# A change to a kernel

A Trainium2 kernel in raw Bass. Each change is traced through the code before it is run; then its result is given, and at the end why.

## The inputs

From the reference program:

~~~python
kernel_name = 'mk_decoder_preln_d1_seqx_r2_9cd521'
~~~

The reference program's inputs, by name, type and shape:

~~~text
x: float32 [2, 2048, 512]
ctx_1024: float32 [2, 77, 512]
mask_BxS2_ik0: int32 [2, 77]
L0_attn_Wq: float32 [1024, 512]
L0_attn_Wk: float32 [1024, 512]
L0_attn_Wv: float32 [1024, 512]
L0_attn_Wo: float32 [512, 1024]
L0_attn_rel_bias: float32 [32, 16]
L0_xattn_Wq: float32 [512, 512]
L0_xattn_bq: float32 [512]
L0_xattn_Wk: float32 [512, 512]
L0_xattn_bk: float32 [512]
L0_xattn_Wv: float32 [512, 512]
L0_xattn_bv: float32 [512]
L0_xattn_Wo: float32 [512, 512]
L0_xattn_bo: float32 [512]
L0_ffn_routing_token: float32 [512]
L0_ffn_gamma_light: float32 [512]
L0_ffn_w1_light: float32 [512, 256]
L0_ffn_b1_light: float32 [256]
L0_ffn_w2_light: float32 [256, 512]
L0_ffn_b2_light: float32 [512]
L0_ffn_gamma_heavy: float32 [512]
L0_ffn_w1_heavy: float32 [512, 2048]
L0_ffn_b1_heavy: float32 [2048]
L0_ffn_w2_heavy: float32 [2048, 512]
L0_ffn_b2_heavy: float32 [512]
~~~

## The kernel

This version passes the check below. Parts that the changes do not touch are left out, as marked.

~~~python
from contextlib import ExitStack
import concourse.bass as bass
from concourse import mybir
F32 = mybir.dt.float32
F32R = mybir.dt.float32r
I32 = mybir.dt.int32
U32 = mybir.dt.uint32
ALU = mybir.AluOpType
ACT = mybir.ActivationFunctionType
AX = mybir.AxisListType
P = 128
NB, S, D = 2, 2048, 512
H, DK = 16, 64
INNER = H * DK
KT = D // P
NT = S // P
BUCKETS, MAX_DIST = 32, 128
EPS = 1e-5
NH = NB * H
QW = 1024
QBLK = S // QW
# ... lines 22 to 24 left out
NEAR = 3 * P
# ... lines 26 to 28 left out
BLOCKS = S // 512
LOOKBACK = 2 * P
def near_columns(step):
    qb, kt = divmod(step, NT)
    first = (kt - 1) * P
    a = max(first, qb * QW, 0)
    b = min(first + NEAR, (qb + 1) * QW)
    return (a - qb * QW, b - qb * QW, a - first) if a < b else None
def segments(step):
    qb, kt = divmod(step, NT)
    near = near_columns(step)
    if near is None:
        return [(0, QW, "after" if kt * P < qb * QW else "before")]
    a, b, _ = near
    parts = [(0, a, "before"), (b, QW, "after"), (a, b, "near")]
    return [p for p in parts if p[0] < p[1]]
NEAR_STEPS = [s for s in range(STEPS) if near_columns(s)]
N_NEAR = len(NEAR_STEPS)
PROJ_GROUPS = {4 * tb + 1 + i: (tb, i) for tb in range(BLOCKS) for i in range(3)}
# ... lines 48 to 58 stand in the diff
        return 0, NT - 1 - LAST_MAX + g
    return 1, g - FIRST_MAX
def attention(nc, io, scr):
    with ExitStack() as c:
        def sb(name, shape, dt=F32):
            return c.enter_context(nc.sbuf_tensor(name, shape, dt))
# ... lines 65 to 67 left out
        xn_lo = sb("xn_lo", [P, KT, S], F32R)
        stacks = sb("stacks", [P, 2, 4, S], F32R)
        QA, KA, QB, KX = range(4)
        first_keys = sb("first_keys", [P, 2, LOOKBACK], F32R)
# ... lines 72 to 78 stand in the diff
        near_bias = sb("near_bias", [P, 2, NEAR])
        near_s = sb("near_s", [P, 2, NEAR])
        far_bias = sb("far_bias", [P, 2, 4])
# ... lines 82 to 85 left out
        sums = sb("sums", [P, 512])
        stats = sb("stats", [P, 2, 6])
        moments = sb("moments", [P, 2, 2])
        rstd = sb("rstd", [P, 2, 2])
        expo = sb("expo", [P, 1])
        ident = sb("ident", [P, P])
# ... lines 92 to 99 stand in the diff
        x_in = c_q[:, 0:2 * D].rearrange("p (a d) -> p a d", d=D)
        xn = c_q[:, 2 * D:4 * D].rearrange("p (a d) -> p a d", d=D)
        v_out = c_k[:, :].rearrange("p (a n) -> p a n", n=INNER)
        bucket = c_d[0:BUCKETS, 0:RT]
        rtab = c_d[0:H, RT:2 * RT]
        wv_in = probs[:, :, :].rearrange("p a (b n) -> p (a b) n", n=1024)
        wv_hi = stacks[:, 1, 0:2, :].rearrange("p a (b n) -> p (a b) n", n=1024)
        wv_lo = stacks[:, 0, 0:2, :].rearrange("p a (b n) -> p (a b) n", n=1024)
        ps = c.enter_context(nc.psum_tensor("ps", [P, 8, 512], F32))
        SC, PV, PB, MX = 0, 4, 5, 6
# ... lines 110 to 117 stand in the diff
        s["xn_stored"] = tuple(sem(f"a_xn_stored_{q}") for q in range(NT // 4))
        s["xn_ready"] = tuple(sem(f"a_xn_ready_{q}") for q in range(BLOCKS))
        block = c.enter_context(nc.Block())
# ... lines 121 to 126 stand in the diff
        def heads(engine, head):
            head(-2, -1, 0)
            head(-1, -1, 1)
            head(0, 0, 0)
            with engine.Fori(0, NH // 2 - 2) as j:
                head(j * 2 + 1, j, 1)
                head(j * 2 + 2, j + 1, 0)
            for n in range(NH - 3, NH):
                head(n, n // 2, n % 2)
        def parts(n):
            inside = not isinstance(n, int)
            carry = inside or n > 0
            own = inside or n >= 0
            nxt = inside or -1 <= n < NH - 1
            prep = inside or n < NH - 2
            return carry, own, nxt, prep
        def has_max(n, g):
            _, own, nxt, _ = parts(n)
            return own if g <= LAST_MAX else nxt
        @block.gpsimd
        def _(pool):
            pool.memset(ones[:], 1.0)
            pool.memset(expo[:], -0.5)
            pool.memset(ident[:], 0.0).then_inc(s["zeros"], 1)
            for side in range(2):
                pool.memset(stacks[0:64, side, QB, :].bitcast(F32), 0.0)
                pool.memset(first_keys[0:64, side, :].bitcast(F32), 0.0).then_inc(s["zeros"], 1)
            pool.wait_ge(s["zeros"], 3)
# ... lines 155 to 163 left out
            def head(n, k, side):
                carry, own, nxt, prep = parts(n)
                if prep:
                    pool.wait_ge(s["w_hi"], n + 3)
                    pool.tensor_tensor(w_lo[:], w_in[:], w_hi[:].bitcast(F32), ALU.subtract).then_inc(s["w_split"], 1)
                if not own:
                    return
                for st in range(STEPS):
# ... lines 172 to 174 left out
                    pool.wait_ge(s["exped"], n * STEPS + st + 1)
                    pr = probs[:, st % PT_RING, :]
                    if kt == 1:
                        past(pool, s["sum_out"], 2 * n + qb - 1)
                        pool.tensor_tensor(acc[:, qb, :], probs[:, (st - 1) % PT_RING, :], pr, ALU.add).then_inc(s["summed"], 2)
                    else:
                        pool.wait_ge(s["summed"], n * STEPS + st)
                        pool.tensor_tensor(acc[:, qb, :], acc[:, qb, :], pr, ALU.add).then_inc(s["summed"], 1)
            heads(pool, head)
        @block.sync
        def _(sp):
# ... lines 186 to 190 left out
            for n in s["xn_stored"] + s["vstored"]:
                sp.sem_inc(n, 1)
            def store_rows(group):
                cols = slice(group * 512, (group + 1) * 512)
                sp.wait_ge(s["xlo"], group * 4 + 4)
                sp.dma_start(scr["xn"][0][:, :, cols], xn_hi[:, :, cols].bitcast(F32)).then_inc(s["xn_stored"][group], 16)
                sp.dma_start(scr["xn"][1][:, :, cols], xn_lo[:, :, cols].bitcast(F32)).then_inc(s["xn_stored"][group], 16)
# ... lines 198 to 208 left out
            sp.dma_start(scr["rtab"], rtab).then_inc(s["bias_stored"], 16)
            sp.dma_start(scr["rconst"], rconst[:]).then_inc(s["bias_stored"], 16)
            sp.wait_ge(s["bias_stored"], 32)
            sp.dma_start(scr["near"], bass.AP(scr["rtab_h"], P - 1, [[RT, H], [-1, P], [1, NEAR]])).then_inc(s["near_tab"], 16)
            norms(1, 0)
            sp.wait_ge(s["near_tab"], 16)
            for side in range(2):
                sp.wait_ge(s["vstored"][side], NB * 16 * NT // 2 + 1)
            for q in range(BLOCKS):
# ... lines 218 to 225 stand in the diff
                    cols = slice(tb * 512, (tb + 1) * 512)
                    sp.wait_ge(s["k_hi"], 4 * m + tb + 1)
                    sp.wait_ge(s["step_lo"], 4 * m + tb + 1)
                    sp.dma_start(stacks[:, side, KX, cols].bitcast(F32), c_k[:, cols]).then_inc(s["fill_max"], 16)
                    sp.dma_start(stacks[:, side, QA, cols].bitcast(F32), c_q[:, cols]).then_inc(s["fill_max"], 16)
                for tb in range(BLOCKS):
                    cols = slice(tb * 512, (tb + 1) * 512)
                    own = slice(LOOKBACK + tb * 512, LOOKBACK + (tb + 1) * 512)
                    for half in range(2):
# ... lines 235 to 240 stand in the diff
                    q0 = qb * QW + half * 512
                    sp.dma_start(scr_ctx[n, :, q0:q0 + 512], ctx_out[64 * half:64 * half + 64, :]).then_inc(s["ctx_stored"], 16)
            def xn_block(tb, reload):
                if reload:
                    cols = slice(tb * 512, (tb + 1) * 512)
                    sp.wait_ge(s["proj"], 4 * H - BLOCKS + tb + 1)
                    sp.dma_start(xn_hi[:, :, cols].bitcast(F32), scr["xn"][0][:, :, cols]).then_inc(s["xn_ready"][tb], 16)
                    sp.dma_start(xn_lo[:, :, cols].bitcast(F32), scr["xn"][1][:, :, cols]).then_inc(s["xn_ready"][tb], 16)
                else:
                    sp.sem_inc(s["xn_ready"][tb], 32)
            def head(n, side, h_next=None, h_weights=None, reload=False):
                carry, own, nxt, prep = parts(n)
                if nxt:
                    fill(n + 1, 1 - side)
                    past(sp, s["pved"], n * STEPS)
                    sp.dma_start(v_head[:, 1 - side, :, :], scr_v[n + 1]).then_inc(s["v_in"][1 - side], 16)
                    sp.dma_start(near_bias[:, 1 - side, :], scr["near"][h_next]).then_inc(s["near_in"][1 - side], 16)
                    sp.dma_start(far_bias[:, 1 - side, :], scr["rconst"][h_next].partition_broadcast(P)).then_inc(s["far_in"][1 - side], 16)
                if h_weights is not None:
                    sp.wait_ge(s["w_split"], n + 3)
                    sp.dma_start(w_in[:], io["wqk"][h_weights]).then_inc(s["w_in"], 16)
                    xn_block(0, reload)
                if own:
                    guard(n, side, 1)
# ... lines 265 to 276 stand in the diff
            head(-2, 0, None, 1)
            head(-1, 1, 0, 2)
            head(0, 0, 1, 3)
            with sp.Fori(0, H // 2 - 2) as j:
# ... lines 281 to 283 left out
            head(H - 3, 1, H - 2, 0, reload=True)
            head(H - 2, 0, H - 1, 1)
            head(H - 1, 1, 0, 2)
            with sp.Fori(0, H // 2 - 2) as j:
                n = j * 2 + H
                head(n, 0, j * 2 + 1, j * 2 + 3)
                head(n + 1, 1, j * 2 + 2, j * 2 + 4)
            head(NH - 4, 0, H - 3, H - 1)
# ... lines 292 to 297 stand in the diff
        def _(pe):
            pe.wait_ge(s["consts_in"], 48)
            pe.matmul(ps[0:H, MX, :], rb_in[:], bucket, start=True, stop=True).then_inc(s["bias_mm"], 1)
# ... lines 301 to 304 left out
            with pe.Fori(0, NB) as b:
                def turn(t):
# ... lines 307 to 310 left out
                    for k in range(KT):
                        mm = pe.transpose(ps[:, t % 2, k * P:(k + 1) * P], xn[:, t % 2, k * P:(k + 1) * P], ident[:])
# ... lines 313 to 327 left out
                for t in range(NT + 1):
                    if t < NT:
                        turn(t)
                    if t >= 1:
# ... lines 332 to 347 stand in the diff
                for a in range(PIECE * piece, PIECE * (piece + 1)):
                    kk, wi, xi = TERMS[a]
                    mm = pe.matmul(ps[:, PB, :], w[wi][:, kk, :], xs[xi][:, kk, tb * 512:(tb + 1) * 512],
                                   start=a == 0, stop=a == len(TERMS) - 1)
                if piece == 2:
                    mm.then_inc(s["proj"], 1)
            def max_half(n, side, g, pair, i):
                late, qt = max_tile(g)
                m, mside = (n + 1, 1 - side) if late else (n, side)
                if i == 0:
                    if late and g == FIRST_MAX and pair == 0:
                        pe.wait_ge(s["fill_max"], FILLS_MAX * (m + 1))
                    past(pe, s["max_done"], NT * 2 * m + 2 * qt + pair)
# ... lines 361 to 363 left out
                if i == 1:
                    mm.then_inc(s["maxed"], 1)
            def score(side, st, half, kind):
# ... lines 367 to 375 left out
            def row_tiles(n, side, g, which, own, base):
# ... lines 377 to 381 left out
                if base and which == 1:
                    mm.then_inc(s["scored"], 1)
            def value(n, k, side, st):
# ... lines 385 to 387 left out
                if kt == 0:
                    past(pe, s["ctx_raw"], 2 * n + qb)
                for half in range(2):
                    mm = pe.matmul(ps[64 * half:64 * half + 64, PV, :], v_head[:, side, kt, :],
# ... lines 392 to 398 stand in the diff
            def head(n, k, side):
                carry, own, nxt, prep = parts(n)
                for g in range(GROUPS):
                    start = g % HALF_GROUPS == 0
                    if own:
                        past(pe, s["exped"], n * STEPS + 2 * g - 1)
                        if g == 0:
                            pe.wait_ge(s["fill_score"], FILLS_SCORE * (n + 1))
                        if start:
                            pe.wait_ge(s["neg_in"], 16 * (2 * n + g // HALF_GROUPS + 1))
                    row_tiles(n, side, g, 0, own, own and not start)
                    for which in range(2):
                        if not own:
                            continue
                        if which == 1:
                            past(pe, s["exped"], n * STEPS + 2 * g)
                        st = 2 * g + which
                        if start:
                            for half in range(2):
                                score(side, st, half, "first")
                        for half in range(2):
                            mm = score(side, st, half, "high")
                        if start or which == 0:
# ... lines 422 to 436 stand in the diff
                        value(n, k, side, 2 * g - 1)
                    elif carry and g == 0:
                        value(n - 1, None, 1 - side, STEPS - 2)
                        value(n - 1, None, 1 - side, STEPS - 1)
                    if g in SUM_GROUPS:
# ... lines 442 to 456 stand in the diff
            act.copy(rtab, ps[0:H, MX, :]).then_inc(s["bias_table"], 1)
            act.wait_ge(s["wv_in"], 16)
            act.copy(wv_hi, wv_in).then_inc(s["wv_hi"], 1)
            with act.Fori(0, NB) as b:
                def hi(t):
# ... lines 462 to 465 left out
                    act.copy(xn_hi[:, :, t * P:(t + 1) * P], ps[:, t % 2, :].rearrange("p (k n) -> p k n", k=KT)).then_inc(s["xhi"], 1)
                def vout(t):
                    g = b * NT + t
                    act.wait_ge(s["vstored"][t % 2], b * (8 * NT) + 16 * (t // 2) + 1)
                    for half in range(2):
                        act.wait_ge(s["vps"], 2 * g + half + 1)
                        act.copy(v_out[:, t % 2, half * 512:(half + 1) * 512], ps[:, 2 + (2 * t + half) % 4, :]).then_inc(s["vout"], 1)
                def store(t):
                    act.wait_ge(s["vout"], (b * NT + t) * 2 + 2)
                    act.dma_start(scr["v"][1 - b, :, :, t, :].rearrange("h p e -> p h e"),
# ... lines 476 to 480 left out
                        vout(t - 1)
                        store(t - 1)
            def split_w(m):
# ... lines 484 to 501 stand in the diff
                act.copy(sums[:], ps[:, PB, :]).then_inc(s["sum_out"], 1)
            def values_out(n, qb):
                act.wait_ge(s["pved"], n * STEPS + NT * (qb + 1))
                past(act, s["ctx_stored"], 32 * (2 * n + qb))
                act.copy(ctx_out[:], ps[:, PV, :]).then_inc(s["ctx_raw"], 1)
            def exp(n, k, side, st):
                act.wait_ge(s["scored"], n * STEPS + st + 1)
                if st == 0:
                    act.wait_ge(s["far_in"][side], k * 16 + 16)
                past(act, s["pved"], n * STEPS + st - PT_RING + 1)
                past(act, s["summed"], n * STEPS + st - PT_RING + 1)
                sc = ps[:, SC + 2 * (st % 2):SC + 2 * (st % 2) + 2, :].rearrange("p a n -> p (a n)")
                if st in NEAR_STEPS:
                    act.wait_ge(s["biased"], n * N_NEAR + NEAR_STEPS.index(st) + 1)
                for a, z, which in segments(st):
                    if which == "near":
                        ins = act.activation(probs[:, st % PT_RING, a:z], near_s[:, st % 2, 0:z - a], ACT.Exp)
                    else:
                        bias = {"before": far_bias[:, side, 1:2], "after": far_bias[:, side, 0:1]}[which]
                        ins = act.activation(probs[:, st % PT_RING, a:z], sc[:, a:z], ACT.Exp, bias=bias)
                ins.then_inc(s["exped"], 1)
# ... lines 523 to 534 stand in the diff
                            step_hi(n + 2, tb)
                        if tb == BLOCKS - 1 and nxt:
# ... lines 537 to 542 stand in the diff
                        values_out(n, 0)
                    if g in SUM_GROUPS:
                        qb = SUM_GROUPS[g]
                        if own if qb == 0 else carry:
                            sums_out(n if qb == 0 else n - 1, qb)
            heads(act, head)
            values_out(NH - 1, 1)
            sums_out(NH - 1, 1)
        @block.vector
        def _(dve):
# ... lines 553 to 557 left out
            dve.tensor_tensor(wv_lo, wv_in, wv_hi.bitcast(F32), ALU.subtract).then_inc(s["wv_lo"], 1)
            with dve.Fori(0, NB) as b:
                def stat(t):
# ... lines 561 to 564 left out
                    dve.sem_inc(s["held"], 1)
# ... lines 566 to 568 left out
                def norm(t):
# ... lines 570 to 573 left out
                    dve.tensor_scalar(xn[:, t % 2, :], x_in[:, t % 2, :], moments[:, t % 2, 0:1], rstd[:, t % 2, 1:2],
                                      ALU.subtract, ALU.mult).then_inc(s["xn"], 1)
                def lo(t):
                    g = b * NT + t
                    dve.wait_ge(s["xhi"], g + 1)
                    dve.tensor_tensor(xn_lo[:, :, t * P:(t + 1) * P], ps[:, t % 2, :].rearrange("p (k n) -> p k n", k=KT),
                                      xn_hi[:, :, t * P:(t + 1) * P].bitcast(F32), ALU.subtract).then_inc(s["xlo"], 1)
# ... lines 581 to 590 left out
            dve.memset(c_d[64:128, 0:LOOKBACK], 0.0).then_inc(s["lead"], 1)
            dve.wait_ge(s["lead"], 1)
            def largest(n, side, g, pair):
# ... lines 594 to 596 left out
                dve.wait_ge(s["maxed"], at + 1)
                dve.tensor_reduce(maxes[:, qt, pair:pair + 1], ps[:, MX:MX + 2, :], AX.XY, ALU.max).then_inc(s["max_done"], 1)
            def guards(m, k, side, half):
                q = slice(half * 8, half * 8 + 8)
                dve.wait_ge(s["max_done"], NT * 2 * m + NT * (half + 1))
                dve.tensor_reduce(max_q[:, q], maxes[:, q, :], AX.X, ALU.max).then_inc(s["neg1"], 1)
# ... lines 603 to 612 stand in the diff
                a, z, j0 = near_columns(st)
                dve.wait_ge(s["scored"], n * STEPS + st + 1)
                if st == 0:
# ... lines 616 to 679 stand in the diff
    return [x for v in s.values() for x in (v if isinstance(v, tuple) else (v,))]
TB = 4
NTILES = NB * NT
# ... lines 683 to 690 left out
def middle(nc, io, scr, out):
    with ExitStack() as c:
        def sb(name, shape, dt=F32):
            return c.enter_context(nc.sbuf_tensor("m_" + name, shape, dt))
# ... lines 695 to 713 left out
        ctx = sb("ctx", [P, 2, INNER // P, P])
# ... lines 715 to 733 left out
        ident = sb("ident", [P, P])
        ps = c.enter_context(nc.psum_tensor("m_ps", [P, 8, 512], F32))
# ... lines 736 to 766 left out
        def _(sp):
# ... lines 768 to 770 left out
            sp.dma_start(mask_i[:], io["mask"].partition_broadcast(P)).then_inc(s["weights_kv"], 16)
            sp.dma_start(bv[:], io["bv"].partition_broadcast(CL)).then_inc(s["weights_kv"], 16)
            for t in range(2):
                sp.dma_start(ctx[:, t, :, :], scr_ctx[0, t]).then_inc(s["ctx_in"][t], 16)
# ... lines 775 to 777 left out
            for dst, name in ROWS_1:
                sp.dma_start(dst[:], io[name].partition_broadcast(P)).then_inc(s["weights_1"], 16)
            for dst, name in LOADS_2:
                sp.dma_start(dst[:], io[name]).then_inc(s["weights_2"], 16)
            for dst, name in ROWS_2:
                sp.dma_start(dst[:], io[name].partition_broadcast(P)).then_inc(s["weights_2"], 16)
            def iteration(j, a, here, last=False):
                side = a % 2
                if here(0) and not last:
                    sp.wait_ge(s["ctx_lo"], j + 1)
                    sp.dma_start(ctx[:, side, :, :], scr_ctx[(j + 2) // NT, (j + 2) % NT]).then_inc(s["ctx_in"][side], 16)
                if here(2):
                    sp.wait_ge(s["r3"], j - 1)
                    sp.dma_start(scr_r3[j - 2], r3[:, side, :]).then_inc(s["r3_stored"][side], 16)
                    if a == 1:
                        sp.dma_start(scr["s"][(j - 5) // TB], sdot[:]).then_inc(s["s_stored"], 16)
# ... lines 794 to 811 left out
        def _(pool):
            pool.memset(expo[:], -0.5)
            pool.memset(k2[:], 0.0).then_inc(s["zero"], 1)
            pool.memset(ident[:], 0.0).then_inc(s["zero"], 1)
# ... lines 816 to 827 left out
            def iteration(j, a, here):
                if here(0):
                    pool.wait_ge(s["ctx_hi"], j + 1)
                    pool.tensor_tensor(ctx_lo[:, a % 2, :, :], ctx[:, a % 2, :, :], ctx_hi[:, a % 2, :, :].bitcast(F32), ALU.subtract).then_inc(s["ctx_lo"], 1)
                if a == 2 and here(2):
                    pool.wait_ge(s["v2"], NB)
                    if known(j - 2):
                        pool.wait_ge(s["o2mm"], j - 2)
                        pool.sem_inc(s["held_pool"], 1)
# ... lines 837 to 967 left out
        def _(act):
# ... lines 969 to 978 left out
            act.copy(wo_hi[:], wo[:]).then_inc(s["wo_hi"], 1)
            def iteration(j, a, here):
                if here(0):
# ... lines 982 to 984 left out
                    act.copy(ctx_hi[:, a % 2, :, :], ctx[:, a % 2, :, :]).then_inc(s["ctx_hi"], 1)
                if here(2):
                    for m in range(CM):
# ... lines 988 to 990 left out
                        act.copy(pt[:, HPT * m:HPT * (m + 1), :], ps[0:CL, TP + m % 2, :].rearrange("p (k n) -> p k n", n=P)).then_inc(s["pt"], 1)
# ... lines 992 to 1030 left out
        def _(dve):
# ... lines 1032 to 1044 left out
                dve.sem_inc(s["held"], 1)
# ... lines 1046 to 1048 left out
            def iteration(j, a, here):
# ... lines 1050 to 1077 left out
                if here(2):
# ... lines 1079 to 1103 left out
                    dve.tensor_scalar(r3[:, a % 2, :], xn3[:, a % 2, :], sq[:, 1:2], float(D) ** 0.5, ALU.mult, ALU.mult).then_inc(s["r3"], 1)
# ... lines 1105 to 1121 left out
def routed(nc, io, scr, out, index):
    with ExitStack() as c:
        def sb(name, shape, dt=F32):
            return c.enter_context(nc.sbuf_tensor("r_" + name, shape, dt))
# ... lines 1126 to 1143 left out
        rows = sb("rows", [P, S])
# ... lines 1145 to 1147 left out
        own = sb("own", [P, P])
        edge_own, edge = sb("edge_own", [P, NB]), sb("edge", [P, NB])
        over, tie, pick = (sb(n, [P, NB, NT]) for n in ("over", "tie", "pick"))
        run, place, zeros = (sb(n, [P, NB, NT]) for n in ("run", "place", "zeros"))
# ... lines 1152 to 1160 left out
        ident, ones = sb("ident", [P, P]), sb("ones", [P, P])
        ps = c.enter_context(nc.psum_tensor("r_ps", [P, 8, 512], F32))
# ... lines 1163 to 1172 left out
        def spread(ap):
            return ap.unsqueeze(2).to_broadcast([P, NB, NT])
        @block.sync
        def _(sp):
            for b in range(NB):
                sp.dma_start(s_max[:, b, 0:NT].rearrange("p (q t) -> p q t", t=TB),
                             scr["s"].rearrange("(b q) p t -> b p q t", b=NB)[b]).then_inc(s["s_in"], 16)
            for dst, name in LOADS:
                sp.dma_start(dst[:], io[name]).then_inc(s["weights"], 16)
            for dst, name in ROWS:
                sp.dma_start(dst[:], io[name].partition_broadcast(P)).then_inc(s["weights"], 16)
        @block.gpsimd
        def _(pool):
            pool.memset(ones[:], 1.0)
            pool.memset(zeros[:], 0.0)
            pool.memset(ident[:], 0.0).then_inc(s["zero"], 1)
# ... lines 1189 to 1193 left out
            for b in range(NB):
                pool.wait_ge(s["index"], b + 1)
                for t in range(HT):
                    pool.indirect_dma_start(r3[:, b, t, :], None, scr["r3"], bass.IndirectOffsetOnAxis(index[b][t][:, 0:1], 0)).then_inc(s["gathered"][b], 16)
# ... lines 1198 to 1205 left out
        def _(pe):
# ... lines 1207 to 1218 left out
            for lv in range(LEVELS):
                pe.wait_ge(s["en"], lv + 1)
                pe.matmul(ps[:, 0, 0:1], own[:], enough[:], start=True, stop=True).then_inc(s["en_mm"], 1)
# ... lines 1222 to 1269 left out
        def _(act):
# ... lines 1271 to 1280 left out
            act.copy(rows[:], ps[:, 4:8, :].rearrange("p a n -> p (a n)")).then_inc(s["bcr"], 1)
            act.wait_ge(s["weights"], N_LOADS)
            for b in range(NB):
                for t in range(HT):
                    act.wait_ge(s["tr"], HT * b + t + 1)
                    act.copy(turned[:, :, t * P:(t + 1) * P], ps[:, t % 2, :].rearrange("p (k n) -> p k n", k=KT)).then_inc(s["trt"], 1)
# ... lines 1287 to 1290 left out
        def _(dve):
# ... lines 1292 to 1301 left out
            with dve.Fori(0, N_ITERS // UNROLL) as r:
                for i in (r * UNROLL + u for u in range(UNROLL)):
                    dve.tensor_tensor(low[:], s_max[:], neg_a[:].unsqueeze(2).to_broadcast([P, NB, NT + 1]), ALU.min).then_inc(s["low"], 1)
                    dve.wait_ge(s["low"], i + 1)
                    dve.tensor_tensor(dif[:], low[:, :, 0:NT], spread(low[:, :, NT]), ALU.subtract).then_inc(s["dif"], 1)
# ... lines 1307 to 1309 left out
                    dve.scalar_tensor_tensor(neg_a[:], logs[:], ROUTE_EPS, low[:, :, NT], ALU.mult, ALU.add).then_inc(s["neg_a"], 1)
                    dve.wait_ge(s["neg_a"], i + 1)
                dve.sem_inc(s["m3"], 1)
            dve.tensor_tensor(low[:, :, 0:NT], s_max[:, :, 0:NT], spread(neg_a[:]), ALU.subtract).then_inc(s["kept"], 1)
# ... lines 1314 to 1319 left out
            dve.tensor_tensor(score[:], ex[:], kept[:], ALU.mult).then_inc(s["score"], 1)
            dve.wait_ge(s["score"], 1)
            dve.tensor_scalar(weight[:], score[:], -1.0, 1.0, ALU.mult, ALU.add).then_inc(s["w"], 1)
# ... lines 1323 to 1327 left out
            for lv in range(LEVELS):
# ... lines 1329 to 1338 left out
                dve.tensor_scalar(found[:], ps[:, 0, 0:1], 1.0, -1.0, ALU.mult, ALU.add).then_inc(s["f1"], 1)
# ... lines 1340 to 1344 left out
            for b in range(NB):
                first = slice(b * P // NB, b * P // NB + 1)
# ... lines 1347 to 1352 left out
            dve.tensor_tensor(tie[:], score[:], spread(edge[:]), ALU.is_equal).then_inc(s["over"], 1)
# ... lines 1354 to 1360 left out
            dve.tensor_tensor(place[:], run[:], tot(2), ALU.subtract).then_inc(s["r2"], 1)
# ... lines 1362 to 1364 left out
            dve.tensor_tensor(place[:], run[:], spread(need[:]), ALU.add).then_inc(s["r3s"], 1)
# ... lines 1366 to 1368 left out
            dve.tensor_tensor(place[:], run[:], tie[:], ALU.mult).then_inc(s["r3s"], 1)
# ... lines 1370 to 1377 left out
            dve.tensor_tensor(place[:], run[:], tot(4), ALU.subtract).then_inc(s["p1"], 1)
# ... lines 1379 to 1381 left out
            dve.tensor_tensor(place[:], run[:], pick[:], ALU.mult).then_inc(s["p2"], 1)
# ... lines 1383 to 1402 left out
            for b in range(NB):
                dve.wait_ge(s["y_in"][b], 16 * HT)
                for t in range(HT):
# ... lines 1406 to 1409 left out
                    dve.scalar_tensor_tensor(y[:, b, t, :], r3[:, b, t, :], picked[:, b, t, 1:2], y[:, b, t, :], ALU.mult, ALU.add).then_inc(s["y"], 1)
# ... lines 1411 to 1413 left out
def program(nc, io, out):
    scr = {}
    index = [[nc.alloc_sbuf_tensor(f"index{b}{t}", [P, 1], I32) for t in range(HT)] for b in range(NB)]
    rt = nc.dram_tensor("scr_rtab", (H, RT), F32, kind="Internal")
    scr["rtab_h"] = rt
    scr["rtab"] = rt.ap()
    scr["rconst"] = nc.dram_tensor("scr_rconst", (H, 4), F32, kind="Internal").ap()
    scr["near"] = nc.dram_tensor("scr_near", (H, P, NEAR), F32, kind="Internal").ap()
# ... lines 1422 to 1427 stand in the diff
    clear(nc, middle(nc, io, scr, out))
    routed(nc, io, scr, out, index)
def kernel(**inputs):
# ... lines 1431 to 1436 left out
    wq = a["L0_attn_Wq"].reshape(H, DK, KT, P)
    wk = a["L0_attn_Wk"].reshape(H, DK, KT, P)
# ... lines 1439 to 1481 left out
    half = BUCKETS // 2
# ... lines 1483 to 1488 left out
~~~

## The check

Each version is built for the chip and then run in the instruction-level simulator with its race detector on. The run must end, and the outputs must be finite and agree with the reference within bounds. A version can fail by a data race, a semaphore race, a deadlock, NaN or inf, wrong values, a read of memory that it has not written, or a refusal by the build. The simulator fills memory that was never written with NaN and refuses most reads of bytes that still belong to an earlier tile.

## Change 1, to the kernel above

~~~diff
--- before.py
+++ after.py
@@ -48,11 +48,10 @@
 EVAC_GROUPS = {4 * tb + 3: tb for tb in range(BLOCKS)}
 SPLIT_GROUPS = {4 * (tb + 1) % GROUPS: tb for tb in range(BLOCKS)}
 FIRST_MAX, LAST_MAX = 3, 2
-TURN_GROUPS = {12: 0, 4: 1}
 SUM_GROUPS = {12: 0, 4: 1}
-RECIP_GROUPS = {13: (0, 0), 14: (0, 2), 5: (1, 0), 6: (1, 2)}
-PIECES = 4
-PIECE_COLS = 512 // PIECES
+RECIP_GROUPS = {13: 0, 5: 1}
+CONTEXT_GROUPS = {14: 0, 6: 1}
+PART = 2 * 512 // P
 FILLS_MAX, FILLS_SCORE = 16 * 2 * BLOCKS, 16 * (3 * BLOCKS + 1)
 def max_tile(g):
     if g <= LAST_MAX:
@@ -72,7 +71,6 @@
         c_q = sb("c_q", [P, S])
         c_k = sb("c_k", [P, S])
         c_d = sb("c_d", [P, LOOKBACK + S])
-        dk = sb("dk", [64, 512])
         v_head = sb("v_head", [P, 2, NT, DK])
         probs = sb("probs", [P, PT_RING, QW])
         acc = sb("acc", [P, QBLK, QW])
@@ -92,8 +90,9 @@
         ones = sb("ones", [P, DK])
         maxes = sb("maxes", [P, NT, 2])
         max_q = sb("max_q", [P, NT])
-        neg_max = sb("neg_max", [P, NT])
-        neg_row = sb("neg_row", [NT // 2, 2, P], F32R)
+        neg_max = sb("neg_max", [P, NT], F32R)
+        part = sb("part", [P, PART])
+        part_inv = sb("part_inv", [P, PART])
         rb_in = sb("rb_in", [BUCKETS, H])
         rb_t = sb("rb_t", [H, BUCKETS])
         rconst = sb("rconst", [H, 4])
@@ -110,8 +109,9 @@
         names = """const_ready consts_in bias_table bias_mm bias_stored wv_in wv_hi wv_lo stat
             moment rstd1 rstd2 xn turned xhi xlo vps vout w_in w_hi w_split
             proj q_hi k_own k_hi q_lo step step_hi step_lo fill_max fill_score
-            maxed max_done neg1 turn_in turn_done neg_ready neg_in
-            scored biased exped summed pved summ sum_out recip ctx_raw ctx near_tab held ctx_stored zeros lead""".split()
+            maxed max_done neg1 neg_ready neg_stored neg_in
+            scored biased exped summed pved summ sum_out spread recip recip_stored recip_in
+            ctx_raw ctx near_tab held ctx_stored zeros lead""".split()
         s = {n: sem("a_" + n) for n in names}
         for n in ("x_in", "vstored", "v_in", "near_in", "far_in"):
             s[n] = (sem(f"a_{n}_0"), sem(f"a_{n}_1"))
@@ -121,6 +121,8 @@
         x_rows = io["x"].rearrange("b (t p) d -> (b t) p d", p=P)
         scr_v = scr["v"].rearrange("b h p t e -> (b h) p t e")
         scr_ctx = scr["ctx"].rearrange("b h e s -> (b h) e s")
+        scr_inv = scr["inv"].rearrange("b h q s -> (b h) q s")
+        scr_neg = scr["neg"].rearrange("b h q s -> (b h) q s")
         def past(engine, name, value):
             if not isinstance(value, int) or value > 0:
                 engine.wait_ge(name, value)
@@ -218,8 +220,10 @@
                 sp.sem_inc(s["xn_ready"][q], 32)
             def guard(m, side, half):
                 sp.wait_ge(s["neg_ready"], 2 * m + half + 1)
+                sp.dma_start(scr_neg[m, half].rearrange("(p t) -> p t", p=P), neg_max[:, half * 8:half * 8 + 8].bitcast(F32)).then_inc(s["neg_stored"], 16)
+                sp.wait_ge(s["neg_stored"], 32 * m + 16 * half + 16)
                 sp.dma_start(stacks[0:1, side, QB, half * QW:(half + 1) * QW].bitcast(F32).rearrange("o (t p) -> o t p", p=P),
-                             neg_row[:, half, :].bitcast(F32)).then_inc(s["neg_in"], 16)
+                             scr_neg[m, half].rearrange("(o p t) -> o t p", o=1, p=P), allow_slow_non_contiguous=True).then_inc(s["neg_in"], 16)
             def fill(m, side):
                 past(sp, s["scored"], (m - 1) * STEPS)
                 for tb in range(BLOCKS):
@@ -235,6 +239,17 @@
                         sp.dma_start(stacks[64 * half:64 * half + 64, side, KA, cols].bitcast(F32), c_d[0:64, own]).then_inc(s["fill_score"], 16)
                     sp.dma_start(stacks[64:128, side, QB, cols].bitcast(F32), c_q[0:64, cols]).then_inc(s["fill_score"], 16)
                 sp.dma_start(first_keys[64:128, side, :].bitcast(F32), c_k[64:128, 0:LOOKBACK]).then_inc(s["fill_score"], 16)
+            def divisors(n, qb):
+                sp.wait_ge(s["sum_out"], 2 * n + qb + 1)
+                for half in range(2):
+                    rows = slice(64 * half, 64 * half + 64)
+                    sp.dma_start(part[rows, :], sums[64 * half:64 * half + 1, :].rearrange("o (p c) -> o p c", c=PART)).then_inc(s["spread"], 16)
+                sp.wait_ge(s["recip"], 2 * n + qb + 1)
+                sp.dma_start(scr_inv[n, qb].rearrange("(p c) -> p c", c=PART), part_inv[:]).then_inc(s["recip_stored"], 16)
+                sp.wait_ge(s["recip_stored"], 32 * n + 16 * qb + 16)
+                for half in range(2):
+                    sp.dma_start(sums[64 * half:64 * half + 64, :],
+                                 scr_inv[n, qb, half * 512:(half + 1) * 512].partition_broadcast(64)).then_inc(s["recip_in"], 16)
             def store_ctx(n, qb):
                 sp.wait_ge(s["ctx"], 2 * n + qb + 1)
                 for half in range(2):
@@ -265,12 +280,14 @@
                 if h_weights is not None:
                     xn_block(1, reload)
                 if carry:
+                    divisors(n - 1, 1)
                     store_ctx(n - 1, 1)
                 if h_weights is not None:
                     xn_block(2, reload)
                 if nxt:
                     guard(n + 1, 1 - side, 0)
                 if own:
+                    divisors(n, 0)
                     store_ctx(n, 0)
                 if h_weights is not None:
                     xn_block(3, reload)
@@ -292,6 +309,7 @@
             head(NH - 3, 1, H - 2)
             head(NH - 2, 0, H - 1)
             head(NH - 1, 1)
+            divisors(NH - 1, 1)
             store_ctx(NH - 1, 1)
             sp.wait_ge(s["ctx_stored"], NH * QBLK * 32)
         @block.tensor
@@ -332,16 +350,11 @@
                         values(t - 1)
             def project(m, tb, piece):
                 if piece == 0:
-                    past(pe, s["k_hi"], 4 * m + tb)
-                    past(pe, s["step"], 4 * m + tb)
+                    past(pe, s["step_lo"], 4 * m + tb)
                     if tb == 1:
                         past(pe, s["sum_out"], 2 * (m - 2))
                     if tb == 3:
                         past(pe, s["sum_out"], 2 * (m - 2) + 1)
-                    if tb == 1:
-                        past(pe, s["neg_ready"], 2 * (m - 2) + 2)
-                    if tb == 3:
-                        past(pe, s["neg_ready"], 2 * (m - 1) + 1)
                     if tb == 0:
                         pe.wait_ge(s["w_split"], m + 1)
                     pe.wait_ge(s["xn_ready"][tb], (m + 1) * 32)
@@ -392,7 +405,9 @@
                                    probs[:, st % PT_RING, half * 512:(half + 1) * 512],
                                    start=kt == 0, stop=kt == NT - 1)
                 mm.then_inc(s["pved"], 1)
-            def sum_of(n, qb):
+            def sum_of(n, qb, stepped):
+                pe.wait_ge(s["step_lo"], stepped)
+                past(pe, s["sum_out"], 2 * n + qb)
                 pe.wait_ge(s["summed"], n * STEPS + NT * (qb + 1))
                 pe.matmul(ps[0:64, PB, :], ones[:], acc[:, qb, 0:512], start=True, stop=True)
                 pe.matmul(ps[64:128, PB, :], ones[:], acc[:, qb, 512:1024], start=True, stop=True).then_inc(s["summ"], 1)
@@ -422,15 +437,6 @@
                             mm.then_inc(s["scored"], 1)
                     if prep and g in PROJ_GROUPS:
                         project(n + 2, *PROJ_GROUPS[g])
-                    if g in TURN_GROUPS:
-                        half = TURN_GROUPS[g]
-                        if own if half else nxt:
-                            m = n if half else n + 1
-                            pe.wait_ge(s["turn_in"], 2 * m + half + 1)
-                            if prep:
-                                pe.wait_ge(s["k_hi"], 4 * (n + 2) + g // 4)
-                                pe.wait_ge(s["step"], 4 * (n + 2) + g // 4)
-                            pe.transpose(ps[0:NT // 2, PB, 0:P], neg_max[:, half * 8:half * 8 + 8], ident[:]).then_inc(s["turn_done"], 1)
                     row_tiles(n, side, g, 1, own, own and not start)
                     if own and g > 0:
                         value(n, k, side, 2 * g - 2)
@@ -442,15 +448,13 @@
                         qb = SUM_GROUPS[g]
                         of = n if qb == 0 else n - 1
                         if own if qb == 0 else carry:
-                            if qb == 1 or nxt:
-                                pe.wait_ge(s["neg_ready"], 2 * (n if qb else n + 1) + qb + 1)
-                            sum_of(of, qb)
+                            sum_of(of, qb, 4 * (n + 2) + g // 4 if prep else 4 * NH)
             pe.wait_ge(s["vout"], NB * 2 * NT)
             heads(pe, head)
             pe.wait_ge(s["exped"], NH * STEPS)
             for st in (STEPS - 2, STEPS - 1):
                 value(NH - 1, None, 1, st)
-            sum_of(NH - 1, 1)
+            sum_of(NH - 1, 1, 4 * NH)
         @block.scalar
         def _(act):
             act.wait_ge(s["bias_mm"], 1)
@@ -484,18 +488,19 @@
                 act.wait_ge(s["w_in"], 16 * (m + 1))
                 past(act, s["proj"], 4 * m)
                 act.copy(w_hi[:], w_in[:]).then_inc(s["w_hi"], 1)
-            def take_out(m, tb):
+            def queries_out(m, tb):
                 cols = slice(tb * 512, (tb + 1) * 512)
                 act.wait_ge(s["proj"], 4 * m + tb + 1)
                 if tb == 0:
                     past(act, s["fill_max"], FILLS_MAX * m)
                     past(act, s["fill_score"], FILLS_SCORE * m)
                 act.copy(c_q[0:64, cols].bitcast(F32R), ps[0:64, PB, :]).then_inc(s["q_hi"], 1)
+            def keys_out(m, tb):
                 act.copy(c_d[64:128, LOOKBACK + tb * 512:LOOKBACK + (tb + 1) * 512], ps[64:128, PB, :]).then_inc(s["k_own"], 1)
-                act.copy(c_k[0:64, cols].bitcast(F32R), ps[64:128, PB, :]).then_inc(s["k_hi"], 1)
+                act.copy(c_k[0:64, tb * 512:(tb + 1) * 512].bitcast(F32R), ps[64:128, PB, :]).then_inc(s["k_hi"], 1)
             def step_hi(m, tb):
                 act.wait_ge(s["step"], 4 * m + tb + 1)
-                act.copy(c_d[0:64, LOOKBACK + tb * 512:LOOKBACK + (tb + 1) * 512].bitcast(F32R), dk[:]).then_inc(s["step_hi"], 1)
+                act.copy(c_d[0:64, LOOKBACK + tb * 512:LOOKBACK + (tb + 1) * 512].bitcast(F32R), ps[0:64, PB, :]).then_inc(s["step_hi"], 1)
             def sums_out(n, qb):
                 act.wait_ge(s["summ"], 2 * n + qb + 1)
                 past(act, s["ctx"], 2 * n + qb)
@@ -523,12 +528,12 @@
             def head(n, k, side):
                 carry, own, nxt, prep = parts(n)
                 for g in range(GROUPS):
+                    if g == 0 and prep:
+                        split_w(n + 2)
                     if own:
                         exp(n, k, side, 2 * g)
-                    if g == 0 and prep:
-                        split_w(n + 2)
                     if prep and g in EVAC_GROUPS:
-                        take_out(n + 2, EVAC_GROUPS[g])
+                        queries_out(n + 2, EVAC_GROUPS[g])
                     if g in SPLIT_GROUPS:
                         tb = SPLIT_GROUPS[g]
                         if tb < BLOCKS - 1 and prep:
@@ -537,6 +542,8 @@
                             step_hi(n + 1, tb)
                     if own:
                         exp(n, k, side, 2 * g + 1)
+                    if prep and g in EVAC_GROUPS:
+                        keys_out(n + 2, EVAC_GROUPS[g])
                     if g == 0 and carry:
                         values_out(n - 1, 1)
                     if g == HALF_GROUPS and own:
@@ -603,10 +610,8 @@
                 dve.wait_ge(s["neg1"], 2 * m + half + 1)
                 if half == 0:
                     dve.wait_ge(s["far_in"][side], k * 16 + 16)
-                dve.tensor_scalar(neg_max[:, q], max_q[:, q], -1.0, far_bias[:, side, 2:3], ALU.mult, ALU.subtract).then_inc(s["turn_in"], 1)
-            def rows(m, half):
-                dve.wait_ge(s["turn_done"], 2 * m + half + 1)
-                dve.tensor_copy(neg_row[:, half, :], ps[0:NT // 2, PB, 0:P]).then_inc(s["neg_ready"], 1)
+                past(dve, s["neg_stored"], 16 * (2 * m + half - 1))
+                dve.tensor_scalar(neg_max[:, q], max_q[:, q], -1.0, far_bias[:, side, 2:3], ALU.mult, ALU.subtract).then_inc(s["neg_ready"], 1)
             def near(n, k, side, st):
                 if st not in NEAR_STEPS:
                     return
@@ -616,64 +621,62 @@
                     dve.wait_ge(s["near_in"][side], k * 16 + 16)
                 sc = ps[:, SC + 2 * (st % 2):SC + 2 * (st % 2) + 2, :].rearrange("p a n -> p (a n)")[:, a:z]
                 dve.tensor_tensor(near_s[:, st % 2, 0:z - a], sc, near_bias[:, side, j0:j0 + z - a], ALU.add).then_inc(s["biased"], 1)
-            def low_parts(m, tb):
+            def queries_low(m, tb):
                 cols = slice(tb * 512, (tb + 1) * 512)
                 dve.wait_ge(s["q_hi"], 4 * m + tb + 1)
                 dve.tensor_tensor(c_q[64:128, cols].bitcast(F32R), ps[0:64, PB, :], c_q[0:64, cols], ALU.subtract).then_inc(s["q_lo"], 1)
+            def step(m, tb):
                 dve.wait_ge(s["k_hi"], 4 * m + tb + 1)
-                past(dve, s["step_lo"], 4 * m + tb)
-                dve.tensor_tensor(dk[:], ps[64:128, PB, :], c_d[64:128, tb * 512:(tb + 1) * 512], ALU.subtract).then_inc(s["step"], 1)
+                dve.wait_ge(s["q_lo"], 4 * m + tb + 1)
+                dve.tensor_tensor(ps[0:64, PB, :], ps[64:128, PB, :], c_d[64:128, tb * 512:(tb + 1) * 512], ALU.subtract).then_inc(s["step"], 1)
             def step_lo(m, tb):
                 cols = slice(tb * 512, (tb + 1) * 512)
                 dve.wait_ge(s["step_hi"], 4 * m + tb + 1)
-                dve.tensor_tensor(c_k[64:128, cols].bitcast(F32R), dk[:], c_d[0:64, LOOKBACK + tb * 512:LOOKBACK + (tb + 1) * 512],
+                dve.tensor_tensor(c_k[64:128, cols].bitcast(F32R), ps[0:64, PB, :], c_d[0:64, LOOKBACK + tb * 512:LOOKBACK + (tb + 1) * 512],
                                   ALU.subtract).then_inc(s["step_lo"], 1)
-            def reciprocals(n, qb, first):
-                if first == 0:
-                    dve.wait_ge(s["sum_out"], 2 * n + qb + 1)
-                for piece in (first, first + 1):
-                    cols = slice(piece * PIECE_COLS, (piece + 1) * PIECE_COLS)
-                    dve.reciprocal(sums[:, cols], sums[:, cols]).then_inc(s["recip"], 1)
+            def reciprocals(n, qb):
+                dve.wait_ge(s["spread"], 64 * n + 32 * qb + 32)
+                past(dve, s["recip_stored"], 32 * n + 16 * qb)
+                dve.reciprocal(part_inv[:], part[:]).then_inc(s["recip"], 1)
             def context(n, qb):
-                dve.wait_ge(s["recip"], (n * QBLK + qb + 1) * PIECES)
+                dve.wait_ge(s["recip_in"], 64 * n + 32 * qb + 32)
                 dve.wait_ge(s["ctx_raw"], 2 * n + qb + 1)
                 dve.tensor_tensor(ctx_out[:], ctx_out[:], sums[:], ALU.mult).then_inc(s["ctx"], 1)
             def head(n, k, side):
                 carry, own, nxt, prep = parts(n)
                 for g in range(GROUPS):
+                    stepped = None
+                    if g in SPLIT_GROUPS:
+                        tb = SPLIT_GROUPS[g]
+                        if tb < BLOCKS - 1 and prep:
+                            stepped = (n + 2, tb)
+                        if tb == BLOCKS - 1 and nxt:
+                            stepped = (n + 1, tb)
                     if has_max(n, g):
                         largest(n, side, g, 0)
                     if own:
                         near(n, k, side, 2 * g)
-                    if g in TURN_GROUPS:
-                        half = TURN_GROUPS[g]
-                        if own if half else nxt:
-                            rows(n if half else n + 1, half)
-                    if prep and g in EVAC_GROUPS:
-                        low_parts(n + 2, EVAC_GROUPS[g])
+                    if stepped:
+                        step(*stepped)
                     if own:
                         near(n, k, side, 2 * g + 1)
                     if has_max(n, g):
                         largest(n, side, g, 1)
+                    if stepped:
+                        step_lo(*stepped)
+                    if prep and g in EVAC_GROUPS:
+                        queries_low(n + 2, EVAC_GROUPS[g])
                     if g == FIRST_MAX + NT // 2 - 1 and nxt:
                         guards(n + 1, k + side, 1 - side, 0)
                     if g == LAST_MAX and own:
                         guards(n, k, side, 1)
-                    if g in SPLIT_GROUPS:
-                        tb = SPLIT_GROUPS[g]
-                        if tb < BLOCKS - 1 and prep:
-                            step_lo(n + 2, tb)
-                        if tb == BLOCKS - 1 and nxt:
-                            step_lo(n + 1, tb)
-                    if g in RECIP_GROUPS:
-                        qb, first = RECIP_GROUPS[g]
-                        if own if qb == 0 else carry:
-                            reciprocals(n if qb == 0 else n - 1, qb, first)
-                            if first:
-                                context(n if qb == 0 else n - 1, qb)
+                    for groups, act_on in ((RECIP_GROUPS, reciprocals), (CONTEXT_GROUPS, context)):
+                        if g in groups:
+                            qb = groups[g]
+                            if own if qb == 0 else carry:
+                                act_on(n if qb == 0 else n - 1, qb)
             heads(dve, head)
-            for first in (0, 2):
-                reciprocals(NH - 1, 1, first)
+            reciprocals(NH - 1, 1)
             context(NH - 1, 1)
     return all_of(s)
 def all_of(s):
@@ -1422,6 +1425,8 @@
     scr["v"] = nc.dram_tensor("scr_v", (NB, H, P, NT, DK), F32, kind="Internal").ap()
     scr["xn"] = nc.dram_tensor("scr_xn", (2, P, KT, S), F32, kind="Internal").ap()
     scr["ctx"] = nc.dram_tensor("scr_ctx", (NB, H, DK, S), F32, kind="Internal").ap()
+    scr["inv"] = nc.dram_tensor("scr_inv", (NB, H, QBLK, QW), F32, kind="Internal").ap()
+    scr["neg"] = nc.dram_tensor("scr_neg", (NB, H, QBLK, QW), F32, kind="Internal").ap()
     clear(nc, attention(nc, io, scr))
     scr["r3"] = nc.dram_tensor("scr_r3", (NB * S, D), F32, kind="Internal").ap()
     scr["s"] = nc.dram_tensor("scr_s", (NBLK, P, TB), F32, kind="Internal").ap()
~~~

### Trace

1. The diff, in order.
 - Constants: `TURN_GROUPS`, `PIECES` and `PIECE_COLS` go. `RECIP_GROUPS` becomes {13: 0, 5: 1}, `CONTEXT_GROUPS` is {14: 0, 6: 1}, and `PART` is 1024 // 128 = 8.
 - Buffers: `dk` and `neg_row` go, `neg_max` becomes F32R, and `part` and `part_inv` [128, 8] arrive.
 - Semaphores: `turn_in` and `turn_done` go; `neg_stored`, `spread`, `recip_stored` and `recip_in` arrive. DRAM views `scr_inv` and `scr_neg` arrive.
 - SP: `guard` bounces the row through `scr_neg`; `divisors` is new and sits before each `store_ctx`.
 - PE: `project` waits `step_lo`; `sum_of` waits `step_lo` and `sum_out`; the transpose block goes.
 - ACT: `take_out` splits into `queries_out` and `keys_out`; `step_hi` reads bank PB; `split_w` moves up.
 - DVE: `rows` goes; `step` writes PB; `reciprocals` and `context` wait on DMAs; the group order changes.
 - `program`: two DRAM tensors.

2. Space and names. `dk` frees 2 KiB per partition and `neg_row` 1 KiB, against 64 bytes for the two `part` tiles, so there is no growth. `part` is written by the two spread DMAs (64 rows each) before `reciprocal`, and `part_inv` by `reciprocal` before its store. No first read precedes its writer.

3. Guard row. Is the transposition right? The store puts `neg_max[p, 8*half+t]` at p*8+t; the read `"(o p t) -> o t p"` gives (t, p), and the destination is `(t p)`. It matches the old transposed row. The read waits `neg_stored` at 32m+16half+16, one 16 per guard. On DVE, `past(... 16 * (2 * m + half - 1))` equals the count after guard (m-1, half), the last reader of those columns. For m=0 it gives -16 and 0, both skipped, and columns 0:8 and 8:16 are disjoint. Closed.

4. Bank PB during the step. Could two engines meet there? `queries_low` waits `q_hi` and reads partitions 0:64 while ACT's `keys_out` reads 64:128; the Trainium skill's PSUM page says different quadrants of one bank do not collide. `step` waits `k_hi` and `q_lo`, then writes ps[0:64, PB], a legal 4-byte VectorE write. ACT's `step_hi` waits `step`, and DVE's `step_lo` waits `step_hi`. The next `project(m, tb, 0)` waits `step_lo` at 4m+tb. For m=0, tb=0 that is zero; for m=1, tb=0 it is 4, met by `step_lo(0, 3)` in group 0 of head -1. Closed.

5. `sum_of`. In head n, group 12 waits `step_lo` 4(n+2)+3 (tb 0..2), group 4 waits 4(n+2)+1. In head NH-2, where `prep` is false, it waits 4*NH = 128, supplied by `step_lo(NH-1, 3)` in group 0. `project` for tb=1 waits `sum_out` 2n, given by `sums_out(n-1, 1)` in group 4. Closed.

6. Divisor data. Rows 0 and 64 of `sums` hold columns 0:512 and 512:1024; each becomes 64×8. A one-partition 3-D view against a 2-D one is the mirror of the earlier `neg_row` DMA. `spread` rises 32 per call to 64n+32qb+32; `recip_stored` rises 16, `recip_in` 32. The rewrite of `sums` follows `recip`, which follows `spread`; the next `sums_out` waits `ctx`. Counts agree.

7. SP queue order against the new DVE waits. SP is now needed between `sum_out` and `recip_in`. In head n the SP order is: `fill(n+1)`, loads, `xn_block(0)`, `guard(n, side, 1)`, `xn_block(1, reload)`, `divisors(n-1, 1)`, `store_ctx(n-1, 1)`, `xn_block(2)`, `guard(n+1, .., 0)`, `divisors(n, 0)`, `store_ctx(n, 0)`, `xn_block(3)`. In ordinary heads `xn_block` only does `sp.sem_inc`. Milestones are then group 2 (guard half 1), 4 (sum qb 1), 10 (guard half 0), 12 (sum qb 0), rising. Ordinary heads close.

8. What of the one head with `reload=True`, `head(H - 3, 1, H - 2, 0, reload=True)`, n=13? There `xn_block(tb, True)` runs `sp.wait_ge(s["proj"], 4 * H - BLOCKS + tb + 1)`: 61, 62, 63, 64 for tb 0..3. PE projects m=n+2=15 in this head; `PROJ_GROUPS` puts piece 2 of tb at group 4tb+3, so 61 arrives in group 3, 62 in group 7, 63 in group 11.
 - tb=0: SP waits until group 3. `guard(13, 1, 1)` then needs the group-2 maxima. PE needs that guard's `neg_in` at group 8. No trouble.
 - tb=1: SP waits for 62, group 7, and only afterwards issues `divisors(12, 1)`, the sole source of the spread DMAs for (12, 1).

9. Does DVE need that spread before group 7? `RECIP_GROUPS[5] = 1`: at the end of group 5 DVE runs `reciprocals(12, 1)`, `dve.wait_ge(s["spread"], 64 * n + 32 * qb + 32)` = 768+32+32 = 832. Before `divisors(12, 1)` only 800 has been issued (25 earlier calls). DVE stops at the end of group 5.

10. Can PE still reach group 7's `project(15, 1, 2)` with DVE stopped? In group 6, `max_tile(6)` is (1, 3), so m=14, qt=3. Pair 0 waits `max_done` 32*14+6, given by `largest` of group 5 pair 1, which precedes `reciprocals`. Pair 1 waits 32*14+7, which only `largest(13, 1, 6, 0)` on DVE can give; that comes in DVE's group 6. The body of `row_tiles` is left out, but `max_half` is printed with that wait, and DVE reduces both pairs of tile qt in group g. PE issues `row_tiles(n, side, g, 1, ...)` at the end of group 6, before any of group 7. PE stops there with `proj` at 61. Nothing else increments `proj`.

11. Cycle: SP waits `proj` 62 from PE; PE waits `max_done` from DVE; DVE waits `spread` 832 from SP. Formerly `reciprocals` waited only `sum_out` from ACT, so DVE never depended on SP at this point. Timing cannot break it, since every edge is an in-order wait.

12. Tail: `divisors(NH-1, 1)` on SP comes after head 31 and pairs with the trailing `reciprocals(NH - 1, 1)`. That would be fine if reached. No race or wrong value was found on the way; the circular wait in head 13 is certain on every schedule, so the forecast is a hang.

Verdict before the run: it deadlocks (chance of passing: 4 in 100).

### Result

The version deadlocked.

~~~text
DeadlockException: Deadlock detected!
simulate(): machine quiescent with 27 timeline(s) still parked — deadlock:
  Core 0: PE waits for DVE, DVE waits for SP, SP waits for PE.
  The program has branches, so an instruction said to be still to come may never run.
  Core 0: PE is stuck at I-3616 (Matmult, kernel.py:375): a_max_done (Sem132) is 454 and must be >= 455. DVE I-7903 (TensorReduce, kernel.py:605) adds 1 on each pass of its loop, and DVE is stuck in that loop at I-12569; 133 more instructions would add to it.
  Core 0: DVE is stuck at I-12569 (FusedRegOps, just before kernel.py:640): a_spread (Sem144) is 800 and must be >= 832. SP I-1407 (DMACopy, kernel.py:246) would add 16, 
~~~

## Trying a fix

Steps 8 to 11 found this fault: DVE waits for `a_spread` 832 at 800, PE for `a_max_done` 455 at 454, and SP for `proj` 62 inside `xn_block(1, reload)`. `divisors(n - 1, 1)` must precede that block; its reload serves head 14, so it can come later.

~~~diff
--- before.py
+++ after.py
@@ -278,10 +278,9 @@
                 if own:
                     guard(n, side, 1)
-                if h_weights is not None:
-                    xn_block(1, reload)
                 if carry:
                     divisors(n - 1, 1)
                     store_ctx(n - 1, 1)
                 if h_weights is not None:
+                    xn_block(1, reload)
                     xn_block(2, reload)
                 if nxt:
~~~

SP now serves groups 4 to 6 of head 13 before it waits for `proj` 62 in group 7 and 63 in group 11; `divisors(13, 0)` still comes in time for group 13. `xn_ready[1]` arrives later, but head n supplies it for m = n+3, first read in group 5 of head n+1. All counts and sizes stay. The remaining risk is a race in the bounces or in bank PB that the hang hid; none shows in the printed lines. Chance of passing: 83 in 100.

The patched version passed the check.

The pass confirms that the stop in head 13 is gone and that no later race or wrong value shows in the simulator; the patched version was not run on a chip. The patch cures the cycle. It gives up issuing `xn_block(1, reload)` before `store_ctx(n - 1, 1)`. The cause's "must precede that block" holds only while `RECIP_GROUPS` keeps its 5: a later group there, with its `CONTEXT_GROUPS` entry, likely cures it too, untried.

## Why change 1 failed

The deciding rule is from the code: a wait holds back everything later in its engine's stream. A chip would hang too: the Trainium skill's overview gives each engine its own instruction stream, synchronised only through semaphores.

The kernel before the change had the same `xn_block` order, but its `reciprocals` waited only for `sum_out` from ACT, so the stalled SP merely delayed `store_ctx`.

The trace in hindsight. Steps 8 to 11 decided it, and they hold. Step 10 leaned on the left-out body of `row_tiles` for both pairs of tile 3 being issued in group 6; PE's reported wait bears that out. SP's stop at 62 is inferred from the code, since the printed message ends before it. The absence of races that steps 2 to 6 argued was not tested past the stop by the first run. The patched version ran to the end and passed, so the simulator found none there. No second fault showed.

To carry over. When a change makes a compute engine wait for a DMA round trip, walk the issuing queue in every variant of the loop body, the one reload head included, and check that no earlier wait on that queue needs progress beyond the point where the compute engine stops.
